# Convolutions, attention and a two-way selective scan over a batch of images

A Trainium2 kernel in Tile, and a series of changes to it. Each change is traced through the code, then its result is given.

The generator `images` emits the tensor work of every image: attention, the paired-row convolution `conv_pairs`, the scan's operands and, after all the `front` parts, `scan_end` and the last convolution; for the last image `program` itself emits the remaining pieces of `scan_end` and that convolution. `scan_core` emits the recurrence tick by tick, and after each tick `program` draws a paced amount of `work` from that generator. PSUM tiles come from one-slot tags such as `s`, `a` and `z` in `ps`, while a second pool is either the narrow one holding `s2` or `wide`, exchanged by `swap`. In the lean form of `conv_pairs` each chunk has a shared group `qs` and two row groups whose banks `add` evicts into `xs`. Tile places the semaphores, and the Python set `ready` acts only while the code is written.

## The inputs

The reference program's inputs, by name, type and shape:

~~~text
x: float32 [4, 128, 64, 64]
L0_conv_Wq: float32 [128, 128]
L0_conv_bq: float32 [128]
L0_conv_Wk: float32 [128, 128]
L0_conv_bk: float32 [128]
L0_conv_Wv: float32 [128, 128]
L0_conv_bv: float32 [128]
L1_conv_weightsxx: float32 [64, 64, 5]
L1_conv_weightsidentity: float32 [64, 64, 6]
L1_conv_XhatXhat: float32 [128, 128, 5, 5]
L1_conv_identity: float32 [128, 128, 1, 1]
L1_conv_indsxx: int32 [5, 5]
L1_conv_indsidentity: int32 [5, 5]
L2_conv_Wx: float32 [128, 128]
L2_conv_bx: float32 [128]
L2_conv_Wp: float32 [128, 128]
L2_conv_bp: float32 [128]
L2_conv_f_conv_w: float32 [64, 4]
L2_conv_f_conv_b: float32 [64]
L2_conv_f_Wd: float32 [64, 64]
L2_conv_f_bd: float32 [64]
L2_conv_f_WB: float32 [64, 64]
L2_conv_f_WC: float32 [64, 64]
L2_conv_f_Alog: float32 [64, 64]
L2_conv_f_D: float32 [64]
L2_conv_r_conv_w: float32 [64, 4]
L2_conv_r_conv_b: float32 [64]
L2_conv_r_Wd: float32 [64, 64]
L2_conv_r_bd: float32 [64]
L2_conv_r_WB: float32 [64, 64]
L2_conv_r_WC: float32 [64, 64]
L2_conv_r_Alog: float32 [64, 64]
L2_conv_r_D: float32 [64]
L3_conv_offset_w1: float32 [128, 128, 3, 3]
L3_conv_offset_b1: float32 [128]
L3_conv_offset_w2: float32 [18, 128, 1, 1]
L3_conv_offset_b2: float32 [18]
L3_conv_main_w: float32 [128, 128, 3, 3]
L3_conv_main_b: float32 [128]
~~~

## The kernel

This version passes the check below. Parts that the changes do not touch are left out, as marked.

~~~python
from contextlib import ExitStack
from itertools import chain
import concourse.bass as bass
import concourse.tile as tile
from concourse import mybir
from concourse._compat import with_exitstack
from concourse.masks import make_identity
F32 = mybir.dt.float32
I32 = mybir.dt.int32
AF = mybir.ActivationFunctionType
ALU = mybir.AluOpType
AX = mybir.AxisListType
PSUM = bass.MemoryType.PSUM
DRAM = bass.MemoryType.DRAM
P = 128
GROUPS = 32
GN_EPS = 1e-5
CH = 1024
MM = 512
HALF = P // 2
PAD = 2
Z_LOW, Z_HIGH = 1e-25, 1e25
PRODUCT, HOP, SLOT, PACE, ENDPACE, AHEAD = 0.86, 1.7, 0.7, 2.8, 1.5, 4
BQ, BK, BX, BP, CONVB, BD, DSKIP, MAINB, CONVW, ALOG = 0, 1, 2, 3, 4, 5, 6, 7, 8, 12
# ... lines 25 to 41 left out
):
    nc = tc.nc
    B, C, H, W = x.shape
    L = H * W
    NCH = L // CH
    NST = vecs.shape[1] - ALOG
    KC = 4
    SG, NI = 32, P // 32
    NTAP = xhat.shape[1]
    HP, WP = H + 2 * PAD, W + 2 * PAD
    NJT = L // P
    NM = L // MM
    TPM = MM // P
    RPM = MM // W
# ... lines 56 to 58 left out
    const = ctx.enter_context(tc.tile_pool(name="const", bufs=1))
    small = ctx.enter_context(tc.tile_pool(name="small", bufs=2))
    dram = ctx.enter_context(tc.tile_pool(name="dram", bufs=2, space=DRAM))
    ps = ctx.enter_context(tc.tile_pool(name="ps", bufs=1, space=PSUM))
    pools, ready = {}, set()
    more = None
    def bank(tag, name):
        return pools.get(tag, ps).tile([P, MM], F32, tag=tag, name=name)
    vec = const.tile([P, ALOG + NST], F32, name="vec")
    nc.scalar.dma_start(vec, vecs)
    wv = const.tile([P, C], F32, name="wv")
    nc.scalar.dma_start(wv, mats[:, 2, :])
    lower = ExitStack()
    pools["big"] = lower.enter_context(tc.tile_pool(name="big", bufs=1))
    pools["bg"] = lower.enter_context(tc.tile_pool(name="bg", bufs=2))
    setup = ExitStack()
    early = setup.enter_context(tc.tile_pool(name="early", bufs=1))
    wm = early.tile([P, 4, C], F32, name="wm")
    nc.scalar.dma_start(wm, mats[:, :4, :])
    wback = const.tile([P, 2, C], F32, name="wback")
# ... lines 79 to 81 left out
    ident = const.tile([P, P], F32, name="ident")
    make_identity(nc, ident)
    ones = const.tile([P, P], F32, name="ones")
    nc.gpsimd.memset(ones, 1.0)
    mhalf = const.tile([P, 1], F32, name="mhalf")
    nc.gpsimd.memset(mhalf, -0.5)
    gcols = const.tile([P, 2, 32], F32, name="gcols")
    nc.gpsimd.memset(gcols, 0.0)
    gsz = C // GROUPS
    def col(i):
        return vec[:, i : i + 1]
    ssm_sb = early.tile([P, 3, HALF], F32, name="ssm_sb")
    nc.scalar.dma_start(ssm_sb, ssm)
    bdiag = const.tile([P, 3, C], F32, name="bdiag")
# ... lines 96 to 99 left out
    NK, NQ = P // SG, NST // NI
    a_neg = const.tile([P, NK * NQ], F32, name="a_neg")
    every = early.tile([P, NK, NQ, NI], F32, name="every")
# ... lines 103 to 108 left out
    sel = const.tile([P, SG], F32, name="sel")
    skip = const.tile([P, P], F32, name="skip")
    wqk = const.tile([P, C], F32, name="wqk")
    bqk = const.tile([P, 1], F32, name="bqk")
    bv_c = const.tile([P, 1], F32, name="bv_c")
    nc.scalar.dma_start(bv_c, bv.rearrange("o c -> c o"))
    with tc.tile_pool(name="qk", bufs=1) as tmp:
        wt = tmp.tile([P, 2, C], F32, name="wt")
# ... lines 117 to 126 left out
    zall = const.tile([P, B * NJT], F32, name="zall")
    zsel = const.tile([P, 1], F32, name="zsel")
    nc.vector.tensor_reduce(zsel, ident[:, 0:P:32], AX.X, ALU.add)
    wtap = const.tile([P, KC, C], F32, name="wtap")
    edge = const.tile([P, KC - 1], F32, name="edge")
    cbias = small.tile([P, 1], F32, tag="cbias", bufs=1, name="cbias")
    hbias = const.tile([P, 1], F32, name="hbias")
    def scan_constants():
# ... lines 135 to 150 left out
        mine = early.tile([P, NI], F32, name="mine")
# ... lines 152 to 168 left out
    LSUM, LDIF = 9, 12
    cs = const.tile([P, 15, C], F32, name="cs")
    m3 = cs[:, : main_w.shape[1], :]
    kept = dram.tile([P, NTAP, C], F32, tag="kept", bufs=1, name="kept")
    kept_sums = dram.tile([P, 10, C], F32, tag="kept_s", bufs=1, name="kept_sums")
    def build_conv_weights(tmp, cw):
        taps5 = cw
        xx_sb = tmp.tile([P, NTAP, C], F32, name="xx_sb")
        nc.sync.dma_start(xx_sb, xhat)
        id_sb = tmp.tile([P, C], F32, name="id_sb")
        nc.sync.dma_start(id_sb, identity)
        picked = tmp.tile([P, 2, NTAP, C // 2], F32, name="picked")
        for n, (which, table, inds) in enumerate((("xx", wxx, indsxx), ("id", wid, indsid))):
# ... lines 182 to 185 left out
            tab = tmp.tile([P, nr, oc], F32, name=f"tab{which}")
            nc.sync.dma_start(tab, table)
            ii = tmp.tile([P, NTAP], I32, name=f"ii{which}")
            nc.sync.dma_start(ii, inds.to_broadcast([P, NTAP]))
            fi = tmp.tile([P, NTAP], F32, name=f"fi{which}")
            nc.vector.tensor_copy(fi, ii)
            ng = tmp.tile([P, NTAP], F32, name=f"ng{which}")
# ... lines 193 to 195 left out
            for r in range(nr):
                hit = tmp.tile([P, NTAP], F32, name=f"hit{which}{r}")
# ... lines 198 to 207 left out
            def every(ap):
                return ap.rearrange("p k (o t) -> p k o t", t=2)[:, :NTAP, :, t]
# ... lines 210 to 222 left out
    ASIZE, VSIZE = HP * (W + PAD) + PAD, (H + 2) * (W + 2) + PAD
    def large(n, name):
        return pools["big"].tile([P, ASIZE], F32, tag=f"A{n % 2}", name=name)
    shared = {}
    def exchange(b):
        if b not in shared:
            shared[b] = shared.get(b - 1)
            if shared[b] is None:
                shared[b] = pools["big"].tile([P, L], F32, tag="xt", name="exchange")
        return shared[b]
    NRING = 8
    gn_work = const.tile([P, 2, 2 * 32], F32, name="gn_work")
    gn_sums = const.tile([P, 2, 32 // gsz], F32, name="gn_sums")
    def stats_tile(name):
        return small.tile([P, NM, 6], F32, tag=f"gn_st{name[0]}", name=f"st_{name}")
    class Sums:
        def __init__(self, name):
            self.sums = small.tile([P, 2, NM], F32, tag=f"gn_su{name[0]}", name=f"su_{name}")
            self.away = small.tile([P, 1], F32, tag=f"gn_aw{name[0]}", name=f"aw_{name}")
            self.begun = False
        def sum(self, i):
            return self.sums[:, 0, i : i + 1]
        def squares(self, i, x, pixel):
            if not self.begun:
                nc.scalar.activation(self.away, pixel, AF.Identity, scale=-1.0)
                self.begun = True
            out = junk if len(x.shape) == 2 else junk.rearrange("p (h w) -> p h w", w=W)
            nc.scalar.activation(
                out, x, AF.Square, bias=self.away, accum_out=self.sums[:, 1, i : i + 1]
            )
        def aggregate(self):
            total = gn_sums[:, 0, 0:2]
            nc.vector.tensor_reduce(total, self.sums, AX.X, ALU.add)
            nc.vector.tensor_scalar(gcols[:, :, 0], total, 1.0 / L, None, ALU.mult)
            nc.vector.tensor_tensor(self.away, gcols[:, 0, 0:1], self.away, ALU.add)
            nc.vector.scalar_tensor_tensor(
                gcols[:, 1, 0:1], self.away, self.away, gcols[:, 1, 0:1], ALU.mult, ALU.subtract
            )
    junk = const.tile([P, MM], mybir.dt.bfloat16, name="junk")
    def group_norm(st, name):
        def tile(tag, *shape):
            return small.tile([P, *shape], F32, tag=f"gn_{tag}", name=f"{tag}_{name}")
# ... lines 265 to 295 left out
    def normalise(dst, src, gn):
        nc.scalar.activation(dst, src, AF.Identity, scale=gn[0], bias=gn[1])
    def attention_start(b, xn):
# ... lines 299 to 305 left out
        v = pools["big"].tile([P, VSIZE], F32, tag="V", name=f"v_{b}")
        v = v[:, : NJT * C].rearrange("p (j c) -> p j c", c=C)
        pvs = {}
        def piece(i):
            cut = bass.ts(i, L // 4)
            normalise(xn[:, cut], xn[:, cut], gn)
        def keys(i):
            tag = "saz"[i % 3] if b == 0 else "s" if i < 3 else ("s", "s2")[i % 2]
            pvs[i] = bank(tag, f"pv_{b}_{i}").rearrange("p (t c) -> p t c", c=C)
            for t in range(TPM):
                nc.tensor.matmul(
                    pvs[i][:, t, :], xn[:, bass.ts(i * TPM + t, P)], wv, start=True, stop=True
                )
        def take(i):
            nc.scalar.copy(v[:, i * TPM : (i + 1) * TPM, :], pvs.pop(i))
# ... lines 321 to 335 left out
    def attention(b, xs, xn, v, st, safe, loads):
# ... lines 337 to 339 left out
        N = NM * NJT
        def after(u, n, f, *args):
            later.setdefault(u + n, []).append((f, args))
        def queries(blk):
            pr = bank("s", f"pr_{b}_{blk}")
            nc.tensor.matmul(pr, wqk, xn[:, bass.ts(blk, MM)], start=True, stop=True)
            rq[blk] = pools["bg"].tile([P, MM], F32, tag="r", name=f"r_{b}_{blk}")
            nc.scalar.activation(rq[blk], pr, AF.Identity, bias=bqk)
        def row_max(blk):
            part = small.tile([P, TPM, NM], F32, tag="part", name=f"part_{b}_{blk}")
# ... lines 350 to 357 left out
            m = small.tile([P, TPM], F32, tag="rmax", name=f"rmax_{b}_{blk}")
# ... lines 359 to 361 left out
            mb[blk] = pools["bg"].tile([P, MM], F32, tag="w", bufs=4, name=f"mb_{b}_{blk}")
            nc.scalar.copy(mb[blk], pb)
        def spread(dst, cols):
            for t in range(TPM):
                nc.tensor.matmul(
                    dst[:, bass.ts(t, P)], cols[:, t : t + 1].to_broadcast([P, P]), ident,
                    start=True, stop=True,
                )
# ... lines 370 to 379 left out
        def values(u):
            blk, j = divmod(u, NJT)
            if j == 0:
                acc[blk] = bank("a", f"acc_{b}_{blk}")
            nc.tensor.matmul(
                acc[blk], v[:, j, :], ring[:, u % NRING, :], start=j == 0, stop=j == NJT - 1
            )
        due = []
        def sums_due(u):
            beside = "collected" in ready
            ready.discard("collected")
            if due and due[0][1] <= u and (beside or u >= due[0][2]):
                sums(due.pop(0)[0])
                return PRODUCT
            return 0.0
# ... lines 395 to 407 left out
        def side_sums(u):
            blk, j = divmod(u, NJT)
            eng, e = (nc.vector, nc.gpsimd)[j % 2], "dp"[j % 2]
            if j < 2:
                sides[blk, e] = fill.tile([P, MM], F32, tag=f"side{e}", name=f"side{e}_{blk}")
# ... lines 413 to 416 left out
        def evict_sums(blk):
            zs = None
            if not fill:
                zs = pools["bg"].tile([P, MM], F32, tag="zs", bufs=1, name=f"zs_{b}_{blk}")
                nc.scalar.copy(zs, zp.pop(blk))
            state[blk] = None, zs
        def evict(blk):
            raw = pools["bg"].tile([P, MM], F32, tag="raw", bufs=1, name=f"raw_{b}_{blk}")
            nc.scalar.copy(raw, acc.pop(blk))
            state[blk] = raw, state[blk][1]
# ... lines 427 to 439 left out
        def invert(blk):
            raw, pz = state[blk]
            z = zall[:, b * NJT + blk * TPM : b * NJT + (blk + 1) * TPM]
            nc.vector.tensor_copy(z, pz[:, :TPM])
            zr = small.tile([P, TPM], F32, tag="zr", name=f"zr_{b}_{blk}")
            nc.vector.reciprocal(zr, z)
            state[blk] = raw, zr
        def widen_out(blk):
            raw, zr = state[blk]
            pb = bank("z", f"pzb_{b}_{blk}")
            spread(pb, zr)
            state[blk] = raw, pb
        def settle(blk):
            raw, pb = state.pop(blk)
            cut = bass.ts(blk, MM)
            nc.vector.tensor_tensor(pb, raw, pb, ALU.mult)
            nc.vector.scalar_tensor_tensor(
                xs[:, cut], pb, bv_c, xs[:, cut], ALU.add, ALU.add, accum_out=st.sum(blk)
            )
            st.squares(blk, xs[:, cut], xs[:, 0:1])
# ... lines 460 to 462 left out
        HELD = 4
# ... lines 464 to 499 left out
        def taps_to(n):
            k = MM // C
            to = ring[:, n, :].rearrange("p (k c) -> p k c", c=C)
            part = kept[:, n * k : min((n + 1) * k, NTAP), :]
            if not fill and part.shape[1]:
                nc.sync.dma_start(to[:, : part.shape[1], :], part)
        values(N - 4)
        yield PRODUCT
        while due:
            sums(due.pop(0)[0])
            yield PRODUCT
        for n in range(NRING - 4):
            taps_to(n)
        if not fill:
            sums(N - 1)
            yield PRODUCT
        taps_to(NRING - 4)
        evict_sums(blk)
        values(N - 3)
        taps_to(NRING - 3)
        yield PRODUCT
        turn(blk)
        values(N - 2)
        taps_to(NRING - 2)
        yield PRODUCT
        invert(blk)
        values(N - 1)
        widen_out(blk)
        evict(blk)
        yield PRODUCT
        settle(blk)
        ready.add((b, "attended"))
        if b > 0:
            ready.add("convolving")
    def conv(b, xs, tag, st, weights, k, finish, name, residual=False):
        pad = k // 2
        hp, wp = H + 2 * pad, W + 2 * pad
        size = VSIZE if tag == "V" else ASIZE
        xp = pools["big"].tile([P, size], F32, tag=tag, name=f"xp{name}_{b}")
        xp = xp[:, : hp * wp].rearrange("p (h w) -> p h w", w=wp)
        nc.gpsimd.memset(xp[:, :pad, :], 0.0)
        nc.gpsimd.memset(xp[:, hp - pad :, :], 0.0)
        nc.gpsimd.memset(xp[:, pad : hp - pad, :pad], 0.0)
        nc.gpsimd.memset(xp[:, pad : hp - pad, wp - pad :], 0.0)
        gn = yield from group_norm(st, f"{name}{b}")
        xh = xs.rearrange("p (h w) -> p h w", w=W)
        def piece(i):
            h0, h1 = i * H // 4, (i + 1) * H // 4
            normalise(xp[:, pad + h0 : pad + h1, pad : pad + W], xh[:, h0:h1, :], gn)
        piece(0)
        yield HOP / 2
        piece(1)
        done = None
        for i in range(NM):
            if i < 2:
                piece(2 + i)
            acc = bank("saz"[i % 3], f"pc{name}_{b}_{i}")
            for t in range(k * k):
                dy, dx = divmod(t, k)
                y = i * RPM + dy
                nc.tensor.matmul(
                    acc.rearrange("p (r w) -> p r w", w=W), weights[:, t, :],
                    xp[:, y : y + RPM, dx : dx + W],
                    start=t == 0, stop=t == k * k - 1 and not residual,
                )
                if t == 2 and done is not None:
                    finish(*done)
                if t % 3 == 2:
                    yield 3 * PRODUCT
            if residual:
                nc.tensor.matmul(acc, ident, xs[:, bass.ts(i, MM)], start=False, stop=True)
            yield PRODUCT
            done = i, acc
        yield HOP
        finish(*done)
    def last_weights():
        half, above = cs[:, LSUM : LSUM + 3, :], cs[:, LDIF : LDIF + 3, :]
        nc.vector.tensor_tensor(half, m3[:, 0:3, :], m3[:, 6:9, :], ALU.add)
        nc.vector.tensor_scalar(half, half, 0.5, None, ALU.mult)
        nc.vector.scalar_tensor_tensor(above, m3[:, 3:6, :], -0.5, half, ALU.mult, ALU.add)
        nc.vector.scalar_tensor_tensor(half, m3[:, 3:6, :], 0.5, half, ALU.mult, ALU.add)
    def conv_last(b, xs, st, finish):
        CK = CH // W // 2
        xp = pools["big"].tile([P, VSIZE], F32, tag="V", name=f"xpl_{b}")
# ... lines 584 to 587 left out
        xh = xs.rearrange("p (h w) -> p h w", w=W)
        def flat(t):
            return t.rearrange("p (h w) -> p h w", w=W)
        def piece(c):
            h0, h1 = 2 * CK * c + (c > 0), min(2 * CK * (c + 1) + 1, H)
            normalise(rows[:, 1 + h0 : 1 + h1, :], xh[:, h0:h1, :], gn)
        combined = {}
        def combine(c):
# ... lines 596 to 600 left out
            ):
                two = pools["hc"].tile([P, CH], F32, tag="hc", name=f"cb_{b}_{c}_{len(made)}")
# ... lines 603 to 606 left out
        def banks_of(c):
            if c % 2:
                return [bank(tag, f"pl{tag}_{b}_{c}") for tag in "sazy"]
            two = [
                pools["wide"].tile([P, CH], F32, tag="da", bufs=2, name=f"pl{n}_{b}_{c}")
                for n in range(2)
            ]
            return [t[:, bass.ts(h, MM)] for t in two for h in range(2)]
        def products(acc, view, w):
            for n, dx in enumerate((1, 0, 2)):
                to = slice(max(1 - dx, 0), W - max(dx - 1, 0))
# ... lines 618 to 622 left out
        def part(c, y):
            return xs[:, bass.ts(c, CH)].rearrange("p (h t w) -> p h t w", t=2, w=W)[:, :, y, :]
# ... lines 625 to 628 left out
        for c in range(NCH):
# ... lines 630 to 638 left out
            ts_ = pools["bg"].tile([P, MM], F32, tag="w", bufs=4, name=f"t_{b}_{c}")
# ... lines 640 to 661 left out
    def conv_pairs(b, xs, tag, st, st2, lean):
        NP, CK = H // 2, CH // W // 2
        WQ = W + PAD
# ... lines 665 to 671 left out
        diffs = pools["big"].tile([P, VSIZE], F32, tag="V", name=f"df_{b}")
        nc.gpsimd.memset(diffs[:, 2 * (NP + 1) * WQ :], 0.0)
        def by_rows(t, n):
            return [t[:, o : o + n * WQ].rearrange("p (h w) -> p h w", w=WQ) for o in (0, PAD)]
        def piece(i):
            h0, h1 = i * H // 4, (i + 1) * H // 4
            normalise(rows[:, PAD + h0 : PAD + h1, PAD:], xh[:, h0:h1, :], gn)
        def odd(j, n):
            nc.gpsimd.tensor_tensor(
                diffs[:, j * WQ : (j + n) * WQ].rearrange("p (h w) -> p h w", w=WQ),
                rows[:, 2 * j + 1 : 2 * (j + n) : 2, :], rows[:, 2 * j + 2 : 2 * (j + n) + 1 : 2, :],
                ALU.subtract,
            )
        def even(j, n):
            at = (NP + j) * WQ
            nc.gpsimd.tensor_tensor(
                diffs[:, at : at + n * WQ].rearrange("p (h w) -> p h w", w=WQ),
                rows[:, 2 * j + 1 : 2 * (j + n) : 2, :], rows[:, 2 * j : 2 * (j + n) - 1 : 2, :],
                ALU.subtract,
            )
        wide = pools.get("fill") if not lean else None
        if wide:
            NC = NP * WQ + PAD
            combos = wide.tile([P, 3, NC], F32, tag="combos", bufs=1, name="combos")
            nc.gpsimd.memset(combos[:, :, NP * WQ :], 0.0)
            views = [by_rows(combos[:, n, :], NP) for n in range(3)]
        def combine(j, n):
            for m, (p, q, op) in enumerate(
                ((1, 2, ALU.add), (0, 2, ALU.subtract), (3, 1, ALU.subtract))
            ):
                a, b_ = (rows[:, 2 * j + r : 2 * (j + n) + r - 1 : 2, :] for r in (p, q))
                nc.vector.tensor_tensor(views[m][0][:, j : j + n, :], a, b_, op)
        def differences(i):
            last = i == 3
            if wide:
                combine(8 * i, 8)
            odd(8 * i, 8 + last)
            even(8 * i + 1, 8 + last)
        padded, differ = by_rows(xp, HP), by_rows(diffs, 2 * (NP + 1))
        def image(r, dx):
            late = dx // PAD > 0
            dx -= late * PAD
            return padded[late][:, r : r + 2 * CK - 1 : 2, dx : dx + W]
        def diff(r, dx):
            late = dx // PAD > 0
            dx -= late * PAD
            return differ[late][:, r : r + CK, dx : dx + W]
        def combo(n):
            def view(r, dx):
                late = dx // PAD > 0
                dx -= late * PAD
                return views[n][late][:, r : r + CK, dx : dx + W]
            return view
        def chunk(t, c, y):
            v = t[:, bass.ts(c, CH)].rearrange("p (h t w) -> p h t w", t=2, w=W)
            return v[:, :, y, :]
        def flat(t):
            return t.rearrange("p (h w) -> p h w", w=W)
        piece(0)
        yield HOP / 2
        piece(1)
        differences(0)
        K5 = 5
        steps, done = [], None
        taps5 = more[0] if wide else exchange(b)[:, : NTAP * C].rearrange("p (k c) -> p k c", c=C)
        def matrix(w, dx):
            if w < SUM12:
                return taps5[:, w * K5 + dx, :]
            if w < HSUM:
                return cs[:, (w - SUM12) * K5 + dx, :]
            return more[1][:, w - HSUM, dx, :]
        def add(c, y, acc):
            i = 2 * c + y
            nc.vector.scalar_tensor_tensor(
                chunk(xs, c, y), flat(acc), 1.0, chunk(xs, c, y), ALU.mult, ALU.add,
                accum_out=st2.sum(i),
            )
            st2.squares(i, chunk(xs, c, y), xs[:, 0:1])
        for c in range(L // CH):
            j = c * CK
            if c < 2:
                piece(2 + c)
            if c < 3:
                differences(c + 1)
            accs = [
                (bank("s", f"pq_{b}_{c}"), ((SUM12, image, 2 * j + 2), (SUM34, image, 2 * j + 4))),
                (bank("a", f"pe0_{b}_{c}"),
                 ((0, image, 2 * j), (1, diff, j), (3, diff, j + 1))),
                (bank("z", f"pe1_{b}_{c}"),
                 ((0, image, 2 * j + 1), (2, diff, NP + j + 1), (4, diff, NP + j + 2))),
            ]
            if wide:
                total, first, last = (combo(n) for n in range(3))
                accs = [
                    (accs[0][0], (accs[0][1][1], (HSUM, total, j))),
                    (bank("y", f"pm_{b}_{c}"), ((HDIF, diff, j),)),
                    (accs[1][0], ((0, first, j), (3, diff, j + 1))),
                    (accs[2][0], ((2, last, j), (4, diff, NP + j + 2))),
                ]
            for n, (acc, parts) in enumerate(accs):
                k, total = 0, len(parts) * K5
                for w, view, r in parts:
                    for dx in range(K5):
                        k += 1
                        nc.tensor.matmul(
                            flat(acc), matrix(w, dx), view(r, dx),
                            start=k == 1, stop=k == total and (n == 0 or not lean),
                        )
                        if k == 3 and done is not None:
                            done()
                            done = None
                        if k % 3 == 0:
                            yield 3 * PRODUCT
                if n == 0:
                    qs = pools["bg"].tile([P, MM], F32, tag="w", bufs=4, name=f"q_{b}_{c}")
                    def done(acc=acc, qs=qs, c=c):
                        nc.scalar.copy(qs, acc)
                        for y in range(0 if lean else 2):
                            nc.gpsimd.tensor_tensor(
                                chunk(xs, c, y), chunk(xs, c, y), flat(qs), ALU.add
                            )
                    yield PRODUCT
                elif wide and n == 1:
                    def done(acc=acc, c=c):
                        for y, op in enumerate((ALU.subtract, ALU.add)):
                            nc.vector.tensor_tensor(
                                chunk(xs, c, y), chunk(xs, c, y), flat(acc), op
                            )
                else:
                    if lean:
                        nc.tensor.matmul(acc, ident, qs, start=False, stop=True)
                        yield PRODUCT
                    def done(acc=acc, c=c, y=n - len(accs) + 2):
                        add(c, y, acc)
        yield HOP
        done()
        ready.add((b, "convolved"))
        ready.discard("convolving")
        while b > 0 and "wide" in pools:
            yield HOP
    def scan_prep(b, xs, st, mats4):
        bc, dd, dxd, xcd, xsd = mats4
        pad = KC - 1
        xn = pools["big"].tile([P, VSIZE], F32, tag="V", name=f"xn2_{b}")
        nc.gpsimd.memset(xn[:, :pad], 0.0)
        nc.gpsimd.memset(xn[:, pad + L : 2 * pad + L], 0.0)
        gn = yield from group_norm(st, f"s{b}")
        def piece(*chunks):
            for i in chunks:
                cut = slice(i * MM, (i + 1) * MM)
                normalise(xn[:, pad + cut.start : pad + cut.stop], xs[:, cut], gn)
            for i in {i // 2 for i in chunks if i % 2}:
                nc.sync.dma_start(xsd[:, bass.ts(i, CH)], xs[:, bass.ts(i, CH)])
        piece(0)
        piece(NM - 1)
        yield HOP
        return scan_operands(b, xn, mats4, piece)
    def scan_operands(b, xn, mats4, piece):
        bc, dd, dxd, xcd, xsd = mats4
        pad = KC - 1
        EVERY = 5
# ... lines 833 to 835 left out
        def taps(i, *ks):
            if ks[0] == 0:
                pts[i] = bank(ring["pt", i], f"pt_{b}_{i}")
            pt = pts[i]
            t = i * MM
            for k in ks:
                lo = L + 2 * pad - 1 - k - t - (MM - 1)
                views = (xn[:, t + k : t + k + MM], xn[:, lo : lo + MM][:, ::-1])
                for d, view in enumerate(views):
                    r = slice(d * HALF, (d + 1) * HALF)
                    nc.tensor.matmul(
                        pt[r, :], wtap[:, k, r], view,
                        start=k == 0, stop=k == KC - 1,
                        tile_position=(0, d * HALF), skip_group_check=True,
                    )
                    if i == 0 and k == 0:
                        nc.tensor.matmul(
                            pt[r, : pad], ident[:, r], edge, start=False, stop=False,
                            tile_position=(0, d * HALF), skip_group_check=True,
                        )
        def halves(i):
# ... lines 857 to 861 left out
            ths[i] = pt if b > 0 else pools["bg"].tile(
# ... lines 863 to 873 left out
        def product(i, m, tag):
            pb = bank(tag, f"pb{m}_{b}_{i}")
            nc.tensor.matmul(pb, bdiag[:, m, :], xc[:, bass.ts(i, MM)], start=True, stop=True)
            return pb
        def row(i, m):
            bs = pools["bg"].tile([P, MM], F32, tag="w", bufs=4, name=f"bs{m}_{b}_{i}")
            (nc.scalar.copy if m == 1 or b > 0 else nc.vector.tensor_copy)(bs, pbs.pop((i, m)))
            c, h = divmod(i, CH // MM)
            nc.sync.dma_start(bc[m - 1][c][:, bass.ts(h, MM)], bs)
        def softplus(i):
            pz = pzs[i]
            nc.scalar.activation(delta[:, bass.ts(i, MM)], pz, AF.Relu, bias=col(BD))
            nc.scalar.activation(pz, pz, AF.Abs, bias=col(BD))
        def digits(i):
            cut = bass.ts(i, MM)
            pz, u = pzs.pop(i), us[i]
            nc.vector.scalar_tensor_tensor(pz, u, 1.0, pz, ALU.subtract, ALU.subtract)
            nc.vector.tensor_tensor(delta[:, cut], delta[:, cut], pz, ALU.subtract)
        def join(c):
            for i in range(c * CH // MM, (c + 1) * CH // MM):
                cut = bass.ts(i, MM)
                eng = nc.vector if b > 0 and c >= NCH // 2 else nc.gpsimd
                eng.tensor_tensor(delta[:, cut], delta[:, cut], us.pop(i), ALU.add)
            nc.sync.dma_start(dd[c], delta[:, bass.ts(c, CH)])
        def drives(c):
            cut = bass.ts(c, CH)
            nc.gpsimd.tensor_tensor(xc[:, cut], delta[:, cut], xc[:, cut], ALU.mult)
            nc.sync.dma_start(dxd[c], xc[:, cut])
        def delta_product(i):
            pzs[i] = product(i, 0, ring["pz", i])
        def row_product(i, m):
            pbs[i, m] = product(i, m, "a")
        def exp(i):
            nc.scalar.activation(pzs[i], pzs[i], AF.Exp, scale=-1.0)
            tag = ("r", "r", "raw", "zs")[i % 4]
            us[i] = pools["bg"].tile(
                [P, MM], F32, tag=tag, bufs=2 if tag == "r" else 1, name=f"u1_{b}_{i}"
            )
            nc.scalar.activation(us[i], pzs[i], AF.Identity, bias=ones[:, 0:1])
        def logs(i, j):
            for n in range(i, j):
                nc.scalar.activation(us[n], us[n], AF.Ln)
# ... lines 916 to 918 left out
        slots = {}
        def at(slot, f, *args):
            slots.setdefault(slot, []).append((f, args))
        for i in range(NM):
# ... lines 923 to 935 left out
        PER = CH // MM
# ... lines 937 to 945 left out
        for n in range(2, NM // 2):
            at(n - 1, piece, n, NM - 1 - n)
        at(2, ready.add, (b, "read"))
        at(EVERY * (NM - 1) + 4, ready.add, (b, "taps"))
        at(EVERY * (NM - 1) + 13, ready.add, "drives")
        ready.add("operands")
        for t in range(max(slots) + 1):
            for f, args in slots.get(t, ()):
                f(*args)
            yield SLOT
        ready.discard("operands")
        ready.discard("drives")
        ready.add((b, "all"))
    KG = NK // 2
    TICKS = NCH * 2 * NQ * KG
    def scan_core(mats4, ynds, before, widen, result):
        ticks = [
            (b, c, d, q, g) for b in range(B)
            for c in range(NCH) for d in range(2) for q in range(NQ) for g in range(KG)
# ... lines 965 to 968 left out
        def to_pool(i):
            if i not in pooled:
                n = i % 5
                pooled[i] = (
                    i % 3 == 2 if "wide" in pools
                    else n == 1 if "drives" in ready
                    else n % 2 == 0 if "operands" in ready else n % 2 == 1
                )
            return pooled[i]
        def at(i):
            b, c, d, q, g = ticks[i]
            n = (d * KG + g) * NQ + q
            return slice(n, n + 1)
        def load(i):
            b, c, d, q, g = ticks[i]
            (bmat, cmat), dd, dxd, xcd, _ = mats4[b]
            if q == 0:
                assert (b, "operands", c) in ready
                for name, src in (("de", dd), ("dx", dxd)):
                    t = pools["rep"].tile([P, CH], F32, tag=name, name=f"{name}_{b}_{c}_{d}_{g}")
# ... lines 989 to 992 left out
            if g == 0:
                for name, src in (("b", bmat), ("c", cmat)):
                    t = pools["rows"].tile([P, CH], F32, tag=name, name=f"{name}r_{b}_{c}_{d}_{q}")
# ... lines 996 to 998 left out
            if d == 0 and q == NQ - 2 and g == 0:
                xcs[b, c] = pools["rows"].tile([P, CH], F32, tag="xc", bufs=1, name=f"xcr_{b}_{c}")
                nc.sync.dma_start(xcs[b, c], xcd[c])
        def decay(i, h):
# ... lines 1003 to 1009 left out
            da = pool.tile([P, size], F32, tag="da", bufs=2 if size == CH else 3, name=f"da_{i}_{h}")
# ... lines 1011 to 1014 left out
        def drive(i):
            b, c, d, q, g = ticks[i]
            dbs[i] = pools["rows"].tile([P, CH], F32, tag="db", name=f"db_{i}")
            nc.gpsimd.tensor_tensor(dbs[i], rep["dx", b, c, d, g], rows["b", b, c, d, q], ALU.mult)
        def recur(i):
            b, c, d, q, g = ticks[i]
            hc = pools["hc"].tile([P, CH], F32, tag="hc", name=f"hc_{i}")
# ... lines 1022 to 1033 left out
        def keep(i):
# ... lines 1035 to 1038 left out
            if b not in last:
                last[b] = small.tile([P, NK * NQ], F32, tag="last", name=f"last_{b}")
            if c + 1 < NCH:
                nc.scalar.copy(last[b][:, at(i)], end)
        def weigh(i):
            b, c, d, q, g = ticks[i]
            if to_pool(i):
                nc.gpsimd.tensor_tensor(hcs[i], hcs[i], rows["c", b, c, d, q], ALU.mult)
        def collect(i):
# ... lines 1048 to 1070 left out
            for h in range(CH // MM):
                r = slice(h * HALF, (h + 1) * HALF)
                nc.tensor.matmul(
                    y[r, :], skip[:, d * HALF : (d + 1) * HALF], xcs[b, c][:, bass.ts(h, MM)],
                    start=False, stop=True, tile_position=(0, h * HALF), skip_group_check=True,
                )
            pieces = [c * (CH // MM) + h for h in range(CH // MM)]
# ... lines 1078 to 1080 left out
            if (b, c, d) == (B - 1, NCH - 1, 1):
                yt = result()
                for m, r in zip(pieces, rs):
                    nc.scalar.copy(yt[r, bass.ts(m, MM)][:, ::-1], y[r, :])
                return
            ys = pools["bg"].tile([P, MM], F32, tag="ys", name=f"ys_{b}_{c}_{d}")
            nc.scalar.copy(ys if d == 0 else ys[:, ::-1], y)
            for m, r in zip(pieces, rs):
                nc.sync.dma_start(ynds[b][m][r, :], ys[r, :])
        n = len(ticks)
        def do(step, i, *args):
            if 0 <= i < n:
                step(i, *args)
        for i in range(-AHEAD, n + 4):
            if (i + AHEAD) % TICKS == 0 and i + AHEAD < n:
                before((i + AHEAD) // TICKS)
            do(drive, i + 2)
            do(keep, i - 1)
            late = i + 1 < n and i >= 0 and widen()
            if not late:
                do(decay, i + 1, 0)
            do(recur, i)
            if late:
                do(keep, i)
                late()
                do(decay, i + 1, 0)
            do(weigh, i - 1)
            do(collect, i - 3)
            yield i
# ... lines 1110 to 1112 left out
    def scan_end(b, xs, st, yt, pieces):
        for i in pieces:
            cut = bass.ts(i, MM)
            po = bank("saz"[i % 3], f"po_{b}_{i}")
            nc.tensor.matmul(po, ident, xs[:, cut], start=True, stop=False)
            nc.tensor.matmul(po, wback[:, i % 2, :], yt[:, cut], start=False, stop=True)
            yield 2 * PRODUCT
            nc.scalar.activation(
                xs[:, cut], po, AF.Identity, bias=col(BP), accum_out=st.sum(i)
            )
            yield PRODUCT
            st.squares(i, xs[:, cut], xs[:, i * MM : i * MM + 1])
    def program(safe):
        nonlocal more
        mats4, ynds, ends = {}, {}, {}
        ready.clear()
        shared.clear()
        if safe:
            nc.sync.dma_start(cs[:, :10, :], kept_sums)
        def load(tile, b):
            for c in range(NCH):
                nc.sync.dma_start(tile[:, bass.ts(c, CH)], xf[b][:, bass.ts(c, CH)])
                yield 0.0
# ... lines 1136 to 1145 left out
        def front(b, xn, v):
# ... lines 1147 to 1153 left out
            def mat(name):
                return dram.tile([NCH, P, CH], F32, tag=name, name=f"{name}_{b}")
            mats4[b] = (
                [mat("bm"), mat("cm")], mat("dd"), mat("dxd"), mat("xcd"),
                dram.tile([P, L], F32, tag="xsd", bufs=B, name=f"xsd_{b}"),
            )
            ynds[b] = dram.tile([NM, P, MM], F32, tag="ynd", bufs=B, name=f"ynd_{b}")
# ... lines 1161 to 1165 left out
        def stage(b, pieces, done):
            if b not in ends:
                xs = pools["big"].tile([P, L], F32, tag=("xt", "A0")[b % 2], name=f"xt_{b}")
# ... lines 1169 to 1179 left out
        def end(b, pieces):
            xs, st, yt = ends[b]
            yield from scan_end(b, xs, st, yt, pieces)
        def back(b):
            xs, st, _ = ends[b]
            def put(i, acc):
                cut = bass.ts(i, MM)
                to = pools["bg"].tile([P, MM], F32, tag="w", bufs=4, name=f"o_{b}_{i}")
                nc.scalar.activation(to, acc, AF.Identity, bias=col(MAINB))
                nc.sync.dma_start(of[b][:, cut], to)
# ... lines 1190 to 1196 left out
        def both(*gens):
            gens, last = list(gens), None
            while gens:
                for g in list(gens):
                    try:
                        yield next(g)
                    except StopIteration as stop:
                        gens.remove(g)
                        last = stop.value if stop.value is not None else last
            return last
        PER = CH // MM
        inner, last = range(PER, NM - PER), range(NM - PER, NM)
        def images():
            begun = yield from start(0)
            for b in range(B):
                begun = yield from front(b, *begun)
            for a in range(B - 1):
                yield from stage(a, range(NM), "scan")
                yield from end(a, range(NM))
                yield from back(a)
            for pieces, done in ((inner, "inner"), (last, "last")):
                yield from stage(B - 1, pieces, done)
                yield from end(B - 1, pieces)
            yield from stage(B - 1, range(PER), "lower")
            ready.add((B - 1, "staged"))
        with ExitStack() as es, tc.manual_schedule():
            if safe:
                pools["big"] = es.enter_context(tc.tile_pool(name="big_safe", bufs=1))
                pools["bg"] = es.enter_context(tc.tile_pool(name="bg_safe", bufs=2))
            banks = es.enter_context(ExitStack())
            pools["s2"] = banks.enter_context(tc.tile_pool(name=f"narrow{safe}", bufs=1, space=PSUM))
            pools.pop("wide", None)
            turns = []
            def widen():
                wide = (B - 1, "all") in ready or "convolving" in ready
                def swap():
                    old, new = ("s2", "wide") if wide else ("wide", "s2")
                    banks.close()
                    del pools[old]
                    turns.append(new)
                    pools[new] = banks.enter_context(
                        tc.tile_pool(name=f"{new}{safe}_{len(turns)}", bufs=1, space=PSUM)
                    )
                return swap if wide != ("wide" in pools) else None
            work = images()
            if not safe:
                with tc.tile_pool(name="fill", bufs=2) as pools["fill"]:
                    while not (0, "begun") in ready:
                        next(work)
                    more = [
                        pools["fill"].tile([P, NTAP, C], F32, tag="taps", bufs=1, name="taps"),
                        pools["fill"].tile([P, 2, 5, C], F32, tag="more", bufs=1, name="more"),
                    ]
                    with tc.tile_pool(name="tables", bufs=1) as tmp:
                        for _ in chain(scan_constants(), build_conv_weights(tmp, more[0]), more_weights(*more)):
                            for _ in range(4):
                                next(work)
                    while (0, "convolved") not in ready:
                        next(work)
                del pools["fill"]
                setup.close()
            pools["rep"] = es.enter_context(tc.tile_pool(name=f"rep{safe}", bufs=3))
            pools["rows"] = es.enter_context(tc.tile_pool(name=f"rows{safe}", bufs=3))
            pools["hc"] = es.enter_context(tc.tile_pool(name=f"hc{safe}", bufs=8))
            pace = PACE
            def before(b):
                nonlocal pace
                while (b, "operands", 0) not in ready:
                    next(work)
                if b + 1 == B:
                    pace = ENDPACE
            def result():
                while (B - 1, "staged") not in ready:
                    next(work, None)
                return ends[B - 1][2]
            credit = 0.0
            for i in scan_core(mats4, ynds, before, widen, result):
                if i % TICKS == 6 and i > TICKS:
                    ready.add((i // TICKS - 1, "scan"))
                if i == B * TICKS - TICKS // NCH + 6:
# ... lines 1277 to 1279 left out
                credit = min(credit + pace / 2, pace)
                while credit > 0:
                    credit -= next(work, pace)
            for _ in work:
                pass
            for _ in chain(end(B - 1, range(PER)), back(B - 1)):
                pass
    program(False)
    lower.close()
    fit = small.tile([P, B * NJT], F32, tag="fit", bufs=1, name="fit")
    nc.vector.tensor_scalar(fit, zall, Z_LOW, None, ALU.is_ge)
    nc.vector.tensor_scalar(zall, zall, Z_HIGH, None, ALU.is_le)
    nc.vector.tensor_tensor(fit, fit, zall, ALU.mult)
    fits = small.tile([P, 1], F32, tag="fits", bufs=1, name="fits")
    nc.vector.tensor_reduce(fits, fit, AX.X, ALU.add)
    out_of_range = small.tile([P, 1], I32, tag="oor", bufs=1, name="out_of_range")
    pf = bank("s", "pfit")
    nc.tensor.matmul(pf[:, 0:1], ones, fits, start=True, stop=True)
    nc.vector.tensor_scalar(out_of_range, pf[:, 0:1], -1.0, float(B * L), ALU.mult, ALU.add)
    again = nc.values_load(out_of_range[0:1, 0:1], min_val=0, max_val=B * L)
# ... lines 1300 to 1304 left out
    def both(name):
        return np.concatenate([np.asarray(i[f"{l2}f_{name}"]), np.asarray(i[f"{l2}r_{name}"])])
    def c_of(a):
        return np.asarray(a).reshape(P, -1)
# ... lines 1309 to 1311 left out
    def radial(a):
        return np.repeat(np.asarray(a).transpose(1, 2, 0), 2, axis=0)
    def taps(a):
        a = np.asarray(a)
        return a.transpose(1, 2, 3, 0).reshape(a.shape[1], -1, a.shape[0])
# ... lines 1317 to 1331 left out
def kernel(**inputs):
# ... lines 1333 to 1337 left out
    args = [
        nc.dram_tensor(k, v.shape, mybir.dt.from_np(v.dtype), kind="ExternalInput").ap()
# ... lines 1340 to 1342 left out
    args.append(nc.dram_tensor("out_0_dram", shape, F32, kind="ExternalOutput").ap())
# ... lines 1344 to 1348 left out
~~~

## The check

Each version is built for the chip and then run in the instruction-level simulator with its race detector on. The run must end, and the outputs must be finite and agree with the reference within bounds. A version can fail by a data race (a PSUM bank conflict among them), a semaphore race, a deadlock, NaN or inf, wrong values, a read of memory that it has not written, or a refusal by the build. The simulator fills memory that was never written with NaN and refuses most reads of bytes that still belong to an earlier tile. Tile gives a tile its slot at its first write; tiles of one tag take their slots in the order in which the code first writes them, while other ready work may be reordered; a deadlock over slots is found when the kernel is built.

## Change 1, to the kernel above

~~~diff
--- before.py
+++ after.py
@@ -747,7 +747,77 @@
                 accum_out=st2.sum(i),
             )
             st2.squares(i, chunk(xs, c, y), xs[:, 0:1])
-        for c in range(L // CH):
+        NCK = L // CH
+        def pairs_by_turns():
+            todo, at = [], {}
+            tags = ("a", "z")
+            qs = {}
+            def group(acc, parts, starts, more):
+                k, total = 0, len(parts) * K5
+                for w, view, r in parts:
+                    for dx in range(K5):
+                        k += 1
+                        nc.tensor.matmul(
+                            flat(acc), matrix(w, dx), view(r, dx),
+                            start=starts and k == 1, stop=k == total and not more,
+                            skip_group_check=not starts,
+                        )
+                        if k == 3:
+                            while todo:
+                                todo.pop(0)()
+                        if k % 3 == 0:
+                            yield 3 * PRODUCT
+            def fill(c, y):
+                at[c, y] = acc = bank(tags[y], f"pe{y}_{b}_{c}")
+                nc.scalar.copy(acc, qs[c])
+            def q(c):
+                acc = bank("s", f"pq_{b}_{c}")
+                j = c * CK
+                yield from group(acc, ((SUM12, image, 2 * j + 2), (SUM34, image, 2 * j + 4)), True, False)
+                yield PRODUCT
+                def left():
+                    qs[c] = pools["bg"].tile([P, MM], F32, tag="w", bufs=4, name=f"q_{b}_{c}")
+                    nc.scalar.copy(qs[c], acc)
+                    if c > 0:
+                        fill(c, 0)
+                todo.append(left)
+            def row(c, y):
+                j = c * CK
+                parts = (
+                    ((0, image, 2 * j), (1, diff, j), (3, diff, j + 1)),
+                    ((0, image, 2 * j + 1), (2, diff, NP + j + 1), (4, diff, NP + j + 2)),
+                )[y]
+                if c == 0:
+                    at[c, y] = bank(tags[y], f"pe{y}_{b}_{c}")
+                acc = at[c, y]
+                yield from group(acc, parts, c == 0, c == 0)
+                if c == 0:
+                    nc.tensor.matmul(acc, ident, qs[c], start=False, stop=True)
+                    yield PRODUCT
+                def left():
+                    add(c, y, acc)
+                    if y == 1 and c + 1 < NCK:
+                        fill(c + 1, 1)
+                todo.append(left)
+            def ahead(c):
+                if c < 2:
+                    piece(2 + c)
+                if c < 3:
+                    differences(c + 1)
+            ahead(0)
+            yield from q(0)
+            for c in range(NCK):
+                yield from row(c, 0)
+                if c + 1 < NCK:
+                    ahead(c + 1)
+                    yield from q(c + 1)
+                yield from row(c, 1)
+            yield HOP
+            while todo:
+                todo.pop(0)()
+        if lean:
+            yield from pairs_by_turns()
+        for c in range(0 if lean else NCK):
             j = c * CK
             if c < 2:
                 piece(2 + c)
@@ -775,7 +845,7 @@
                         k += 1
                         nc.tensor.matmul(
                             flat(acc), matrix(w, dx), view(r, dx),
-                            start=k == 1, stop=k == total and (n == 0 or not lean),
+                            start=k == 1, stop=k == total,
                         )
                         if k == 3 and done is not None:
                             done()
@@ -786,7 +856,7 @@
                     qs = pools["bg"].tile([P, MM], F32, tag="w", bufs=4, name=f"q_{b}_{c}")
                     def done(acc=acc, qs=qs, c=c):
                         nc.scalar.copy(qs, acc)
-                        for y in range(0 if lean else 2):
+                        for y in range(2):
                             nc.gpsimd.tensor_tensor(
                                 chunk(xs, c, y), chunk(xs, c, y), flat(qs), ALU.add
                             )
@@ -798,13 +868,11 @@
                                 chunk(xs, c, y), chunk(xs, c, y), flat(acc), op
                             )
                 else:
-                    if lean:
-                        nc.tensor.matmul(acc, ident, qs, start=False, stop=True)
-                        yield PRODUCT
                     def done(acc=acc, c=c, y=n - len(accs) + 2):
                         add(c, y, acc)
-        yield HOP
-        done()
+        if not lean:
+            yield HOP
+            done()
         ready.add((b, "convolved"))
         ready.discard("convolving")
         while b > 0 and "wide" in pools:
~~~

In the lean path of `conv_pairs`, the change reorders the row groups and, after the first chunk, replaces the identity product of `qs` with a ScalarE copy of `qs` into the bank before unflagged matmuls. Two things are to be checked: whether the written-bits of banks `a` and `z` are set wherever `fill` seeds them, and whether each `fill` follows the last read of that bank's earlier tile.

`bank("a", ...)` and `bank("z", ...)` find no such key in `pools`, so they come from `ps` with `bufs=1`: each tag is one fixed bank. In `row(0, y)` the first of 15 products has `start=True` and writes `flat(acc)`, all 512 fp32 columns on 128 partitions, the whole bank. The Trainium skill's PSUM page says that such a matmul clears the bits and sets those it writes, that ScalarE writes leave them alone, and that an unflagged matmul adds where they are set. For `c > 0` `starts` is false, so no printed line of `pairs_by_turns` clears them again, and the products add onto the copied `qs[c]`. `skip_group_check=not starts` exempts these groups from the group check.

The order is `q(0)`, `row(0,0)`, `q(1)`, `row(0,1)`, `row(1,0)`, `q(2)` and so on, and `todo` is drained at the third product of each group. While a chunk follows, `add(c, 0, acc)` is emitted inside `q(c+1)`; `fill(c+1, 0)` one group later, inside `row(c,1)`. `fill(c+1, 1)` stands behind `add(c, 1, acc)` in one closure. Each fill therefore follows the old tile's last read and precedes its own row group, and the closing `while todo` emits the last `add`.

Verdict: it passes the check.

Result: the version passed the check.

## Change 2, to the kernel above

This one passes the check and is taken as given; a later change starts from it.

~~~diff
--- before.py
+++ after.py
@@ -529,8 +529,6 @@
         yield PRODUCT
         settle(blk)
         ready.add((b, "attended"))
-        if b > 0:
-            ready.add("convolving")
     def conv(b, xs, tag, st, weights, k, finish, name, residual=False):
         pad = k // 2
         hp, wp = H + 2 * pad, W + 2 * pad
@@ -806,9 +804,6 @@
         yield HOP
         done()
         ready.add((b, "convolved"))
-        ready.discard("convolving")
-        while b > 0 and "wide" in pools:
-            yield HOP
     def scan_prep(b, xs, st, mats4):
         bc, dd, dxd, xcd, xsd = mats4
         pad = KC - 1
@@ -970,7 +965,7 @@
             if i not in pooled:
                 n = i % 5
                 pooled[i] = (
-                    i % 3 == 2 if "wide" in pools
+                    i % 3 == 2 if ticks[i][0] + 1 == B
                     else n == 1 if "drives" in ready
                     else n % 2 == 0 if "operands" in ready else n % 2 == 1
                 )
@@ -1096,13 +1091,14 @@
                 before((i + AHEAD) // TICKS)
             do(drive, i + 2)
             do(keep, i - 1)
-            late = i + 1 < n and i >= 0 and widen()
+            late = widen is not None and i + 1 < n and ticks[i][0] == B - 1 and widen()
             if not late:
                 do(decay, i + 1, 0)
             do(recur, i)
             if late:
                 do(keep, i)
                 late()
+                widen = None
                 do(decay, i + 1, 0)
             do(weigh, i - 1)
             do(collect, i - 3)
@@ -1223,21 +1219,17 @@
             if safe:
                 pools["big"] = es.enter_context(tc.tile_pool(name="big_safe", bufs=1))
                 pools["bg"] = es.enter_context(tc.tile_pool(name="bg_safe", bufs=2))
-            banks = es.enter_context(ExitStack())
+            banks = ExitStack()
             pools["s2"] = banks.enter_context(tc.tile_pool(name=f"narrow{safe}", bufs=1, space=PSUM))
             pools.pop("wide", None)
-            turns = []
             def widen():
-                wide = (B - 1, "all") in ready or "convolving" in ready
                 def swap():
-                    old, new = ("s2", "wide") if wide else ("wide", "s2")
                     banks.close()
-                    del pools[old]
-                    turns.append(new)
-                    pools[new] = banks.enter_context(
-                        tc.tile_pool(name=f"{new}{safe}_{len(turns)}", bufs=1, space=PSUM)
+                    pools["wide"] = es.enter_context(
+                        tc.tile_pool(name=f"wide{safe}", bufs=1, space=PSUM)
                     )
-                return swap if wide != ("wide" in pools) else None
+                    del pools["s2"]
+                return swap if (B - 1, "all") in ready else None
             work = images()
             if not safe:
                 with tc.tile_pool(name="fill", bufs=2) as pools["fill"]:
@@ -1267,7 +1259,7 @@
                     pace = ENDPACE
             def result():
                 while (B - 1, "staged") not in ready:
-                    next(work, None)
+                    next(work)
                 return ends[B - 1][2]
             credit = 0.0
             for i in scan_core(mats4, ynds, before, widen, result):
~~~

## Change 3, on top of change 2

~~~diff
--- before.py
+++ after.py
@@ -797,8 +797,11 @@
                             )
                 else:
                     if lean:
-                        nc.tensor.matmul(acc, ident, qs, start=False, stop=True)
-                        yield PRODUCT
+                        nc.tensor.matmul(acc, ident, qs, start=False, stop=False)
+                        nc.tensor.matmul(
+                            flat(acc), ident, chunk(xs, c, n - 1), start=False, stop=True
+                        )
+                        yield 2 * PRODUCT
                     def done(acc=acc, c=c, y=n - len(accs) + 2):
                         add(c, y, acc)
         yield HOP
@@ -1259,7 +1262,7 @@
                     pace = ENDPACE
             def result():
                 while (B - 1, "staged") not in ready:
-                    next(work)
+                    next(work, None)
                 return ends[B - 1][2]
             credit = 0.0
             for i in scan_core(mats4, ynds, before, widen, result):
~~~

In lean `conv_pairs`, the change appends an identity matmul of `chunk(xs, c, n - 1)` to each row group, leaves `add` as it is, and gives `next(work)` in `result` a default. Two things are to be checked: whether `xs` enters the value that `add` writes exactly once, and whether the `start` and `stop` flags keep the longer accumulation in `acc` one group.

In the lean path `len(accs)` is 3, so the row groups are `n` 1 and 2 and `y` is `n - 1`. The new matmul multiplies `ident` by `chunk(xs, c, n - 1)`, which adds the old rows to `acc`: the bank now holds the 15 products, `qs` and `xs`. `add` is untouched. Its `scalar_tensor_tensor` takes `flat(acc)` times 1.0 and adds `chunk(xs, c, y)`, the same rows, still old because only this instruction writes them. What lands in `xs` is the convolution plus twice the residual.

The flags are in order. `start` is set at `k == 1` only, the 15th product does not stop because `(n == 0 or not lean)` is false, `qs` has `stop=False` and the last product `stop=True`. It is one group, so the extra term really is accumulated. The default in `next(work, None)` issues no instruction.

The doubled rows feed `st2.sum(i)` and `st2.squares`, then the scan's normalisation. They also travel as they are: `scan_prep` sends them to `xsd`, and `scan_end` adds its `xs` through `ident`. The output of every lean image carries the surplus residual.

Verdict: it gives wrong values.

Result: the version gave wrong values.

~~~text
output 0 (4, 128, 64, 64): relative error 3.251e-01 (under 2e-2 is asked for); farthest at (1, 51, 2, 50): 5.911242961883545 for 0.7096084356307983
~~~

## Change 4, to the kernel above

~~~diff
--- before.py
+++ after.py
@@ -529,8 +529,6 @@
         yield PRODUCT
         settle(blk)
         ready.add((b, "attended"))
-        if b > 0:
-            ready.add("convolving")
     def conv(b, xs, tag, st, weights, k, finish, name, residual=False):
         pad = k // 2
         hp, wp = H + 2 * pad, W + 2 * pad
~~~

The change stops `attention` from adding `"convolving"` to `ready`, leaving the code that discards it, tests it and waits on `wide` in place. Two things are to be checked: whether `pools["wide"]` still exists whenever `conv_last` asks for it, and whether the remaining wait `while b > 0 and "wide" in pools` in `conv_pairs` can always end.

`widen` computes `wide = (B - 1, "all") in ready or "convolving" in ready`. No printed line adds `"convolving"` any more, so only the first term remains, and the pools change once, from `s2` to `wide`. The kernel above serves `conv_last` by the same term: its `conv_pairs` discards `"convolving"` and waits until `wide` has gone, so the last image's operands are built with the narrow pool in place. `images` runs every `front` before the first `back`, and `end(0)` stands between. There `scan_end` yields three `PRODUCT` for each of the `NM` pieces, about 20.6 units when `NM` is 8. Each yield of `scan_core` adds `pace / 2`, at most 1.4, to a credit capped at 2.8, so these pieces span several ticks, and each tick with `i >= 0` and `i + 1 < n` calls `widen` first. `wide` is there in time.

The wait in `conv_pairs` tests `"wide" in pools`. That key is set only in `swap`, after `(B - 1, "all")`, which is the last statement of `scan_operands` for the last image. By then every `conv_pairs` is over, so the loop body never runs. `program` also clears `ready` and pops `wide` at its start. `s2` stays in `pools` through all fronts, so the `s2` tiles of `keys` never fall back on `ps`.

Verdict: it passes the check.

Result: the version passed the check.

## Change 5, to the kernel above

~~~diff
--- before.py
+++ after.py
@@ -775,7 +775,7 @@
                         k += 1
                         nc.tensor.matmul(
                             flat(acc), matrix(w, dx), view(r, dx),
-                            start=k == 1, stop=k == total and (n == 0 or not lean),
+                            start=k == 1, stop=k == total,
                         )
                         if k == 3 and done is not None:
                             done()
@@ -786,7 +786,7 @@
                     qs = pools["bg"].tile([P, MM], F32, tag="w", bufs=4, name=f"q_{b}_{c}")
                     def done(acc=acc, qs=qs, c=c):
                         nc.scalar.copy(qs, acc)
-                        for y in range(0 if lean else 2):
+                        for y in range(2):
                             nc.gpsimd.tensor_tensor(
                                 chunk(xs, c, y), chunk(xs, c, y), flat(qs), ALU.add
                             )
@@ -798,17 +798,13 @@
                                 chunk(xs, c, y), chunk(xs, c, y), flat(acc), op
                             )
                 else:
-                    if lean:
-                        nc.tensor.matmul(acc, ident, qs, start=False, stop=True)
-                        yield PRODUCT
                     def done(acc=acc, c=c, y=n - len(accs) + 2):
                         add(c, y, acc)
-        yield HOP
-        done()
+        if not lean:
+            yield HOP
+            done()
         ready.add((b, "convolved"))
         ready.discard("convolving")
-        while b > 0 and "wide" in pools:
-            yield HOP
     def scan_prep(b, xs, st, mats4):
         bc, dd, dxd, xcd, xsd = mats4
         pad = KC - 1
@@ -825,6 +821,8 @@
         piece(0)
         piece(NM - 1)
         yield HOP
+        while b > 0 and "wide" in pools:
+            yield HOP
         return scan_operands(b, xn, mats4, piece)
     def scan_operands(b, xn, mats4, piece):
         bc, dd, dxd, xcd, xsd = mats4
~~~

In lean `conv_pairs`, the change adds `qs` to `xs` on GpSimd instead of by identity matmul, makes the closing `done()` conditional on `not lean`, and moves the wait on `wide` into `scan_prep`. Two things are to be checked: whether every lean row group has its `add` run, including the last, and whether `scan_prep` before the wait needs no `s2` bank.

Each group leaves its closing work in `done`, which the next group calls at `k == 3`. The `qs` closure of group 0 is called in group 1, `add(c, 0, acc)` in group 2, and `add(c, 1, acc)` in group 0 of chunk `c + 1`. After the last chunk no group follows, so its `add(c, 1, acc)` hangs on the `done()` behind the loop. That call now stands under `if not lean:`. A lean image never makes it.

The missing call has `i = 2 * c + y` with `c = NCH - 1` and `y = 1`, which is `NM - 1`. Neither `st2.sum(i)` nor the `accum_out` of `st2.squares` writes that column, so both rows of the `[P, 2, NM]` tile `su_{name}` keep an unwritten last element. `aggregate` reduces all of `self.sums` with `tensor_reduce(total, self.sums, AX.X, ALU.add)` and reads it. The last chunk's odd rows of `xs` lack the products of their row group as well, so a chip would also be wrong.

In `scan_prep` the printed lines before the moved wait take a `V` tile, memset, run `group_norm`, normalise and start a DMA; none asks for `s2`. The statistics are needed by that `group_norm`, ahead of the wait, so the unwritten sums are met there.

Verdict: it reads memory that it has not written, or goes out of bounds.

Result: the version read memory that it had not written, or went out of bounds.

~~~text
RuntimeError: Attempt to read data for sbuf tensor su_s1_7128 (id: 814) accessed memory that's partially uninitialized
~~~
